# Attention phase rescheduled: LN1 statistics on VectorE, D-term on GpSimd, fp16 normalised tiles, and loads and transposes redistributed over SP and ACT

A Trainium2 kernel in raw Bass for eight cores, reviewed for correctness before it was run.

## The reference

~~~python
import numpy as np
import jax
import jax.numpy as jnp
def _softmax(x, axis=-1):
    return jax.nn.softmax(x, axis=axis)
def _gelu(x):
    return jax.nn.gelu(x, approximate=True)
def _silu(x):
    return jax.nn.silu(x)
def _sigmoid(x):
    return jax.nn.sigmoid(x)
def _layernorm(x, axis=-1, eps=1e-5):
    m = jnp.mean(x, axis=axis, keepdims=True)
    v = jnp.var(x, axis=axis, keepdims=True)
    return (x - m) / jnp.sqrt(v + eps)
def _scatter_add(tgt, idx, src, axis=0):
    return tgt.at[idx].add(src)
def _segment_sum(src, seg, n):
    return jax.ops.segment_sum(src, seg, n)
kernel_name = 'mk_seq_preln_d1_jaxref_2048_65b3bd'
def setup_inputs(seed: int = 0):
    np.random.seed(seed)
    _w = jnp.asarray
    def _L0_attn_setup():
        import jax, jax.numpy as jnp
        import numpy as np
        BATCH, SEQ, D_MODEL, D_STATE = (4, 4096, 2048, 1024)
        key = jax.random.key(seed)
        kx, kb, kc = jax.random.split(key, 3)
        x = jax.random.normal(kx, (BATCH, SEQ, D_MODEL), dtype=jnp.float32)
        B = jax.random.normal(kb, (D_STATE, D_MODEL), dtype=jnp.float32) * 0.01
        C = jax.random.normal(kc, (D_MODEL, D_STATE), dtype=jnp.float32) * 0.01
        D = jnp.zeros((D_MODEL,), dtype=jnp.float32)
        return {'x': x, 'B': B, 'C': C, 'D': D}
    _L0_attn_in = _L0_attn_setup()
    def _L0_ffn_setup():
        import jax, jax.numpy as jnp
        import numpy as np
        DIM = 2048
        HID = 5632
        ZERO_POINT = 128.0
        def _qlinear(x, wq, scale):
            W = (wq.astype(jnp.float32) - ZERO_POINT) * scale[:, None]
            return jnp.einsum('bsd,hd->bsh', x, W)
        key = jax.random.key(seed)
        ks = jax.random.split(key, 7)
        B, S = (4, 2048)
        sg = jax.random.uniform(ks[1], (HID,)) * (0.02 / np.sqrt(DIM)) + 0.0001
        su = jax.random.uniform(ks[3], (HID,)) * (0.02 / np.sqrt(DIM)) + 0.0001
        sd = jax.random.uniform(ks[5], (DIM,)) * (0.02 / np.sqrt(HID)) + 0.0001
        return {'x': jax.random.normal(ks[0], (B, S, DIM), dtype=jnp.float32), 'wq_gate': jax.random.randint(ks[2], (HID, DIM), 0, 256, dtype=jnp.int32), 's_gate': sg, 'wq_up': jax.random.randint(ks[4], (HID, DIM), 0, 256, dtype=jnp.int32), 's_up': su, 'wq_down': jax.random.randint(ks[6], (DIM, HID), 0, 256, dtype=jnp.int32), 's_down': sd}
    _L0_ffn_in = _L0_ffn_setup()
    _d = {
        "L0_attn_x": _L0_attn_in["x"],
        "L0_attn_B": _L0_attn_in["B"],
        "L0_attn_C": _L0_attn_in["C"],
        "L0_attn_D": _L0_attn_in["D"],
        "L0_ffn_wq_gate": _L0_ffn_in["wq_gate"],
        "L0_ffn_s_gate": _L0_ffn_in["s_gate"],
        "L0_ffn_wq_up": _L0_ffn_in["wq_up"],
        "L0_ffn_s_up": _L0_ffn_in["s_up"],
        "L0_ffn_wq_down": _L0_ffn_in["wq_down"],
        "L0_ffn_s_down": _L0_ffn_in["s_down"],
    }
    _x0 = _d["L0_attn_x"]
    _d["L0_attn_x"] = jax.random.normal(jax.random.fold_in(jax.random.key(seed), 1), (16, 2048, 2048), dtype=_x0.dtype)
    del _x0
    return _d
def reference(L0_attn_x, L0_attn_B, L0_attn_C, L0_attn_D, L0_ffn_wq_gate, L0_ffn_s_gate, L0_ffn_wq_up, L0_ffn_s_up, L0_ffn_wq_down, L0_ffn_s_down):
    def _L0_attn_ref(x, B, C, D):
        import jax, jax.numpy as jnp
        import numpy as np
        BATCH, SEQ, D_MODEL, D_STATE = (4, 4096, 2048, 1024)
        state = jnp.tanh(jnp.einsum('bsd,nd->bsn', x, B))
        return jnp.einsum('bsn,dn->bsd', state, C) + D * x
    def _L0_ffn_ref(x, wq_gate, s_gate, wq_up, s_up, wq_down, s_down):
        import jax, jax.numpy as jnp
        import numpy as np
        DIM = 2048
        HID = 5632
        ZERO_POINT = 128.0
        def _qlinear(x, wq, scale):
            W = (wq.astype(jnp.float32) - ZERO_POINT) * scale[:, None]
            return jnp.einsum('bsd,hd->bsh', x, W)
        gate = _qlinear(x, wq_gate, s_gate)
        gate = jax.nn.silu(gate)
        up = _qlinear(x, wq_up, s_up)
        return _qlinear(gate * up, wq_down, s_down)
    x = L0_attn_x
    x = x + _L0_attn_ref(_layernorm(x, axis=-1), L0_attn_B, L0_attn_C, L0_attn_D)
    x = x + _L0_ffn_ref(_layernorm(x, axis=-1), L0_ffn_wq_gate, L0_ffn_s_gate, L0_ffn_wq_up, L0_ffn_s_up, L0_ffn_wq_down, L0_ffn_s_down)
    return x
~~~

## The kernel before

This version passed the check below.

~~~python
import numpy as np
import ml_dtypes
import concourse.bass as bass
import concourse.mybir as mybir
from concourse.bass_utils import run_bass_kernel_spmd
from contextlib import ExitStack
F32 = mybir.dt.float32
BF16 = mybir.dt.bfloat16
FP16 = mybir.dt.float16
I32 = mybir.dt.int32
AF = mybir.ActivationFunctionType
ALU = mybir.AluOpType
NCORE = 8
TOK = 4096
D = 2048
NST = 1024
HID = 5632
DC = D // 128
NCH = NST // 128
HC = HID // 128
SL = 4
NBLK = TOK // 512
NT = TOK // 128
PT = 1024
NPASS = TOK // PT
GT = PT // 128
NW = 2 * HC + SL * 11
NX = 10
NRING = 6
NLQ = 3
NX1 = 12
NTMP = 4
EPS = 1e-5
class Lane:
    def __init__(self, sem):
        self.sem = sem
        self.n = 0
class Stream:
    def __init__(self, sem):
        self.sem = sem
        self.n = 0
        self.ops = []
        self.passed = {}
    def wait(self, *tokens):
        for t in tokens:
            if t is None:
                continue
            sem, value = t
            if self.passed.get(sem.name, 0) >= value:
                continue
            self.passed[sem.name] = value
            self.ops.append(lambda e, s=sem, v=value: e.wait_ge(s, v))
    def do(self, fn, *tokens, mark=True):
        self.wait(*tokens)
        if not mark:
            self.ops.append(fn)
            return None
        self.n += 1
        self.ops.append(lambda e, f=fn: f(e).then_inc(self.sem, 1))
        return (self.sem, self.n)
    def dma(self, lane, fn, *tokens):
        self.wait(*tokens)
        lane.n += 16
        self.ops.append(lambda e, f=fn: f(e).then_inc(lane.sem, 16))
        return (lane.sem, lane.n)
    def run(self, engine):
        for op in self.ops:
            op(engine)
def build_nc():
    nc = bass.Bass("TRN2", target_bir_lowering=False)
    xin = nc.dram_tensor("xin", [TOK, D], F32, kind="ExternalInput").ap()
    wgi = nc.dram_tensor("wgi", [HC, 128, D], I32, kind="ExternalInput").ap()
    wui = nc.dram_tensor("wui", [HC, 128, D], I32, kind="ExternalInput").ap()
    wdi = nc.dram_tensor("wdi", [SL * 11, 128, D], I32, kind="ExternalInput").ap()
    bmi = nc.dram_tensor("bmi", [NCH, 128, D], F32, kind="ExternalInput").ap()
    cmi = nc.dram_tensor("cmi", [SL, 2, 128, D], F32, kind="ExternalInput").ap()
    sgc = nc.dram_tensor("sgc", [128, HC], F32, kind="ExternalInput").ap()
    suc = nc.dram_tensor("suc", [128, HC], F32, kind="ExternalInput").ap()
    sdb = nc.dram_tensor("sdb", [SL, 128, 512], F32, kind="ExternalInput").ap()
    dbc = nc.dram_tensor("dbc", [128, D], F32, kind="ExternalInput").ap()
    out = nc.dram_tensor("out", [TOK, D], F32, kind="ExternalOutput").ap()
    gu_img = nc.dram_tensor("gu_img", [2 * HC, 128, D], FP16, kind="Internal").ap()
    d_img = nc.dram_tensor("d_img", [SL * 11, 128, D], BF16, kind="Internal").ap()
    x1_d = nc.dram_tensor("x1_d", [TOK, D], F32, kind="Internal").ap()
    h2_d = nc.dram_tensor("h2_d", [TOK, D], FP16, kind="Internal").ap()
    with ExitStack() as ctx:
        E = ctx.enter_context
        SGC = E(nc.sbuf_tensor("SGC", [128, HC], F32))
        SUC = E(nc.sbuf_tensor("SUC", [128, HC], F32))
        NEGH = E(nc.sbuf_tensor("NEGH", [128, 1], F32))
        S1T = E(nc.sbuf_tensor("S1T", [128, 12], F32))
        S2T = E(nc.sbuf_tensor("S2T", [128, 12], F32))
        MEANT = E(nc.sbuf_tensor("MEANT", [128, 12], F32))
        MSQT = E(nc.sbuf_tensor("MSQT", [128, 12], F32))
        VART = E(nc.sbuf_tensor("VART", [128, 12], F32))
        RSTDT = E(nc.sbuf_tensor("RSTDT", [128, 12], F32))
        NMRT = E(nc.sbuf_tensor("NMRT", [128, 12], F32))
        S1P = E(nc.sbuf_tensor("S1P", [128, 4, SL], F32))
        S1J = E(nc.sbuf_tensor("S1J", [128, SL], F32))
        BNS = E(nc.sbuf_tensor("BNS", [128, 2, 4, 6], F32))
        BNA = E(nc.sbuf_tensor("BNA", [128, 2, 2], F32))
        with ExitStack() as actx:
            A = actx.enter_context
            WB = A(nc.sbuf_tensor("WB", [128, NCH, DC, 128], BF16))
            WC = A(nc.sbuf_tensor("WC", [128, SL, NCH, 512], BF16))
            SFM = A(nc.sbuf_tensor("SFM", [128, NCH, 512], BF16))
            DBC = A(nc.sbuf_tensor("DBC", [128, D], F32))
            TD = [A(nc.sbuf_tensor(f"TD{i}", [128, 512], F32)) for i in range(2)]
            HTM = [A(nc.sbuf_tensor(f"HTM{i}", [128, D], BF16)) for i in range(4)]
            H2T = [A(nc.sbuf_tensor(f"H2T{i}", [128, D], FP16)) for i in range(2)]
            XT = [None] * NX
            for i in (8, 9, 0, 1, 2, 3, 4, 5, 6, 7):
                XT[i] = A(nc.sbuf_tensor(f"XT{i}", [128, D], F32))
            HFM1 = A(nc.sbuf_tensor("HFM1", [128, DC, 512], BF16))
        with ExitStack() as sctx:
            BST = [sctx.enter_context(nc.sbuf_tensor(f"BSTP{i}", [128, 8 * 1024], F32))
                   for i in range(1)]
            BST = [sctx.enter_context(nc.sbuf_tensor(f"BST{i}", [128, D], F32))
                   for i in range(4)]
        HFM2 = E(nc.sbuf_tensor("HFM2", [128, DC, PT], FP16))
        GFM = E(nc.sbuf_tensor("GFM", [128, HC, PT], BF16))
        X1S = [E(nc.sbuf_tensor(f"X1S{i}", [128, 512], F32)) for i in range(NX1)]
        TMP = [E(nc.sbuf_tensor(f"TMP{i}", [128, 512], F32)) for i in range(NTMP)]
        SDP = [E(nc.sbuf_tensor(f"SDP{i}", [128, 512], F32)) for i in range(2)]
        LQ = [E(nc.sbuf_tensor(f"LQ{i}", [128, D], I32)) for i in range(NLQ)]
        RING = [E(nc.sbuf_tensor(f"RING{i}", [128, D], BF16)) for i in range(NRING)]
        PS = E(nc.psum_tensor("PS", [128, 8, 512], F32))
        def lane(name):
            return Lane(E(nc.semaphore(name)))
        SP = Stream(E(nc.semaphore("SP_DONE")))
        ACT = Stream(E(nc.semaphore("ACT_DONE")))
        DVE = Stream(E(nc.semaphore("DVE_DONE")))
        POOL = Stream(E(nc.semaphore("POOL_DONE")))
        PE = Stream(E(nc.semaphore("PE_DONE")))
        L_X = [lane(f"L_X{i}") for i in range(NX)]
        L_BST = [lane(f"L_BST{i}") for i in range(4)]
        L_CON = [lane(f"L_CON{i}") for i in range(3)]
        L_X1W = [lane(f"L_X1W{i}") for i in range(NX)]
        L_H2W = [lane(f"L_H2W{i}") for i in range(2)]
        L_TP = [lane(f"L_TP{i}") for i in range(4)]
        L_TPH = [lane(f"L_TPH{i}") for i in range(GT)]
        L_LQ = [lane(f"L_LQ{i}") for i in range(NLQ)]
        L_RING = [lane(f"L_RING{i}") for i in range(NRING)]
        L_IMG = [lane(f"L_IMG{i}") for i in range(NRING)]
        L_X1 = [lane(f"L_X1_{i}") for i in range(NX1)]
        L_OUT = [lane(f"L_OUT{i}") for i in range(NX1)]
        L_SD = [lane(f"L_SD{i}") for i in range(2)]
        block = E(nc.Block())
        bank_free = [None] * 8
        x_loaded = {}
        x1_stored = {}
        h2_stored = {}
        ln2_applied = {}
        tp_done = [None] * 4
        ln1_applied = {}
        ln1_rstd = {}
        dterm_done = {}
        b_cast = {}
        c_cast = {}
        mm_b_last = {}
        mm_c_last = {}
        def load_x(gi):
            s = gi % NX
            x_loaded[gi] = ACT.dma(
                L_X[s], lambda e: e.dma_start(out=XT[s][:], in_=xin[gi * 128:(gi + 1) * 128, :]),
                x1_stored.get(gi - NX), ln2_applied.get(gi - NX))
        def var_to_rstd(col, after):
            t = DVE.do(lambda e: e.tensor_scalar(
                MEANT[:, col:col + 1], S1T[:, col:col + 1], 1.0 / D, None, ALU.mult), *after)
            t = DVE.do(lambda e: e.tensor_scalar(
                MSQT[:, col:col + 1], MEANT[:, col:col + 1], MEANT[:, col:col + 1], -EPS,
                ALU.mult, ALU.add), t)
            t = DVE.do(lambda e: e.scalar_tensor_tensor(
                VART[:, col:col + 1], S2T[:, col:col + 1], 1.0 / D, MSQT[:, col:col + 1],
                ALU.mult, ALU.subtract), t)
            return POOL.do(lambda e: e.tensor_tensor(
                RSTDT[:, col:col + 1], VART[:, col:col + 1], NEGH[:], ALU.pow), t, negh)
        ln1_tok = {}
        def ln1_sum(gi):
            t, s = gi % 4, gi % NX
            ln1_tok[gi, 1] = ACT.do(lambda e: e.activation(
                HTM[t][:], XT[s][:], AF.Copy, accum_out=S1T[:, gi % 8:gi % 8 + 1]),
                x_loaded[gi], tp_done[t], dterm_done.get(gi - 4))
        def ln1_square(gi):
            t, s = gi % 4, gi % NX
            ln1_tok[gi, 2] = ACT.do(lambda e: e.activation(
                HTM[t][:], XT[s][:], AF.Square, accum_out=S2T[:, gi % 8:gi % 8 + 1]), ln1_tok[gi, 1])
        def ln1_stats(gi):
            t = gi % 4
            ln1_rstd[gi] = var_to_rstd(gi % 8, [ln1_tok[gi, 1], ln1_tok[gi, 2]])
        def ln1_nmr(gi):
            t = gi % 4
            ln1_tok[gi, 3] = DVE.do(lambda e: e.scalar_tensor_tensor(
                NMRT[:, gi % 8:gi % 8 + 1], MEANT[:, gi % 8:gi % 8 + 1], -1.0, RSTDT[:, gi % 8:gi % 8 + 1],
                ALU.mult, ALU.mult), ln1_rstd[gi])
        def ln1_apply(gi):
            t, s = gi % 4, gi % NX
            ln1_applied[gi] = ACT.do(lambda e: e.activation(
                HTM[t][:], XT[s][:], AF.Identity, bias=NMRT[:, gi % 8:gi % 8 + 1],
                scale=RSTDT[:, gi % 8:gi % 8 + 1]), ln1_rstd[gi], ln1_tok[gi, 3])
        def ln1_on_dve(gi):
            t, s, j = gi % 4, gi % NX, gi // 2
            for c in range(4):
                tok = DVE.do(lambda e, c=c: e.bn_stats(
                    BNS[:, j, c, :], XT[s][:, c * 512:(c + 1) * 512]), x_loaded[gi])
            tok = DVE.do(lambda e: e.bn_aggr(BNA[:, j, :], BNS[:, j, :, :]), tok)
            DVE.do(lambda e: e.tensor_scalar(
                MEANT[:, gi % 8:gi % 8 + 1], BNA[:, j, 0:1], 1.0, None, ALU.mult), tok)
            tok = DVE.do(lambda e: e.tensor_scalar(
                VART[:, gi % 8:gi % 8 + 1], BNA[:, j, 1:2], EPS, None, ALU.add), tok)
            ln1_rstd[gi] = POOL.do(lambda e: e.tensor_tensor(
                RSTDT[:, gi % 8:gi % 8 + 1], VART[:, gi % 8:gi % 8 + 1], NEGH[:], ALU.pow), tok, negh)
            ln1_applied[gi] = DVE.do(lambda e: e.tensor_scalar(
                HTM[t][:], XT[s][:], MEANT[:, gi % 8:gi % 8 + 1], RSTDT[:, gi % 8:gi % 8 + 1],
                ALU.subtract, ALU.mult), ln1_rstd[gi], tok)
        def transpose_h1(gi):
            t = gi % 4
            tp_done[t] = SP.dma(
                L_TP[t], lambda e: e.dma_start(
                    out=HFM1[:, :, t * 128:(t + 1) * 128], in_=HTM[t][:], transpose=True),
                ln1_applied[gi], mm_b_last.get(gi // 4 - 1))
        td = [None, None]
        def dterm(gi):
            t, s = gi % 4, gi % NX
            q = [slice(c * 512, (c + 1) * 512) for c in range(4)]
            def part(c):
                return DVE.do(lambda e: e.scalar_tensor_tensor(
                    TD[c % 2][:], XT[s][:, q[c]], MEANT[:, gi % 8:gi % 8 + 1], DBC[:, q[c]],
                    ALU.subtract, ALU.mult), ln1_applied[gi], ln1_rstd[gi], dbc_loaded, td[c % 2])
            def add(c, tok):
                td[c % 2] = DVE.do(lambda e: e.scalar_tensor_tensor(
                    XT[s][:, q[c]], TD[c % 2][:], RSTDT[:, gi % 8:gi % 8 + 1], XT[s][:, q[c]],
                    ALU.mult, ALU.add), tok)
            tok = part(0)
            for c in range(4):
                nxt = part(c + 1) if c < 3 else None
                add(c, tok)
                tok = nxt
            dterm_done[gi] = (DVE.sem, DVE.n)
        def tanh(b, n, mm):
            tok = ACT.do(lambda e: e.activation(
                SFM[:, n, :], PS[:, n % 4, :], AF.Tanh), mm, mm_c_last.get(b - 1))
            bank_free[n % 4] = tok
            return tok
        def mm_b(b, n):
            tok = None
            PE.wait(bank_free[n % 4], b_cast.get(n), *tp_done)
            for c in range(DC):
                tok = PE.do(lambda e, c=c: e.matmul(
                    PS[:, n % 4, :], WB[:, n, c, :], HFM1[:, c, :],
                    start=(c == 0), stop=(c == DC - 1)), mark=(c == DC - 1))
            mm_b_last[b] = tok
            return tok
        def mm_c(b, g, s, m, tanhs):
            bank = 4 + m % 4
            PE.wait(bank_free[bank])
            for n in range(NCH):
                PE.wait(tanhs[n], c_cast.get((s, n // 4)))
                tok = PE.do(lambda e, n=n: e.matmul(
                    PS[:, bank, :], SFM[:, n, g * 128:(g + 1) * 128], WC[:, s, n, :],
                    start=(n == 0), stop=(n == NCH - 1)), mark=(n == NCH - 1))
            mm_c_last[b] = tok
            return tok
        def evac_c(b, g, s, m, mm):
            bank, slot = 4 + m % 4, (4 * b + g) % NX
            tok = DVE.do(lambda e: e.scalar_tensor_tensor(
                XT[slot][:, s * 512:(s + 1) * 512], PS[:, bank, :], 1.0,
                XT[slot][:, s * 512:(s + 1) * 512], ALU.mult, ALU.add,
                accum_out=S1P[:, g, s:s + 1]), mm, dterm_done[4 * b + g])
            bank_free[bank] = tok
            return tok
        ln2_tok = {}
        def ln2_square(b, g, ev):
            gi = 4 * b + g
            ln2_tok[gi, 2] = ACT.do(lambda e: e.activation(
                H2T[g % 2][:], XT[gi % NX][:], AF.Square, accum_out=S2T[:, 8 + g:9 + g]),
                ev, h2_stored.get(gi - 2))
        def ln2_stats(b, g):
            gi = 4 * b + g
            tok = DVE.do(lambda e: e.tensor_scalar(
                S1J[:], S1P[:, g, :], 1.0, 0.0, ALU.mult, ALU.add,
                accum_out=S1T[:, 8 + g:9 + g]), (DVE.sem, DVE.n))
            ln2_tok[gi, 3] = var_to_rstd(8 + g, [tok, ln2_tok[gi, 2]])
        def ln2_apply(b, g):
            gi = 4 * b + g
            i = 8 + g
            ln2_applied[gi] = DVE.do(lambda e: e.tensor_scalar(
                H2T[g % 2][:], XT[gi % NX][:], MEANT[:, i:i + 1], RSTDT[:, i:i + 1],
                ALU.subtract, ALU.mult), ln2_tok[gi, 3])
        def store_x1(b, g, ev):
            gi = 4 * b + g
            x1_stored[gi] = SP.dma(
                L_X1W[gi % NX], lambda e: e.dma_start(
                    out=x1_d[gi * 128:(gi + 1) * 128, :], in_=XT[gi % NX][:]), ev)
        def store_h2(b, g):
            gi = 4 * b + g
            h2_stored[gi] = SP.dma(
                L_H2W[g % 2], lambda e: e.dma_start(
                    out=h2_d[gi * 128:(gi + 1) * 128, :], in_=H2T[g % 2][:]), ln2_applied[gi])
        w_ready = {}
        w_done = {}
        w_img = {}
        lq_dq = {}
        lq_loaded = {}
        f_free = {}
        def is_gu(k):
            return k < 2 * HC
        def w_view(w):
            r = RING[w % NRING][:]
            return r.bitcast(FP16) if is_gu(w % NW) else r
        def load_lq(i):
            src = (wui if i % 2 else wgi)[i // 2] if is_gu(i) else wdi[i - 2 * HC]
            lq_loaded[i] = SP.dma(
                L_LQ[i % NLQ], lambda e: e.dma_start(out=LQ[i % NLQ][:], in_=src),
                lq_dq.get(i - NLQ), *f_free.get(("lq", i), ()))
        def dequant(i):
            dst = w_view(i)
            lq_dq[i] = DVE.do(lambda e: e.tensor_scalar(
                dst, LQ[i % NLQ][:], -128.0, None, ALU.add),
                lq_loaded[i], w_done.get(i - NRING), w_img.get(i - NRING),
                *f_free.get(("ring", i), ()))
            w_ready[i] = lq_dq[i]
            img = gu_img[i] if is_gu(i) else d_img[i - 2 * HC]
            w_img[i] = POOL.dma(
                L_IMG[i % NRING], lambda e: e.dma_start(out=img, in_=dst), lq_dq[i])
        def load_w(w):
            k = w % NW
            img = gu_img[k] if is_gu(k) else d_img[k - 2 * HC]
            dst = w_view(w)
            w_ready[w] = SP.dma(
                L_RING[w % NRING], lambda e: e.dma_start(out=dst, in_=img),
                w_done.get(w - NRING), w_img.get(w - NRING), w_img[k])
        def get_weight(w):
            if w >= NPASS * NW:
                return
            if w < NW:
                dequant(w)
                if w + NLQ < NW:
                    load_lq(w + NLQ)
            else:
                load_w(w)
        hf_ready = [None] * GT
        def load_h2(p):
            for g in range(GT):
                gi = GT * p + g
                hf_ready[g] = SP.dma(
                    L_TPH[g], lambda e, g=g, gi=gi: e.dma_start(
                        out=HFM2[:, :, g * 128:(g + 1) * 128],
                        in_=h2_d[gi * 128:(gi + 1) * 128, :], transpose=True),
                    h2_stored[gi], *f_free[("hfm", p)])
        x1_ready = {}
        x1_out = {}
        def load_x1(e_):
            if e_ >= NPASS * SL * GT:
                return
            p, s, g = e_ // (SL * GT), (e_ // GT) % SL, e_ % GT
            gi = GT * p + g
            x1_ready[e_] = ACT.dma(
                L_X1[e_ % NX1], lambda e: e.dma_start(
                    out=X1S[e_ % NX1][:],
                    in_=x1_d[gi * 128:(gi + 1) * 128, s * 512:(s + 1) * 512]),
                x1_stored[gi], x1_out.get(e_ - NX1), *f_free.get(("x1", e_), ()))
        sd_ready = {}
        sd_used = {}
        def load_sd(i):
            if i >= NPASS * SL:
                return
            sd_ready[i] = ACT.dma(
                L_SD[i % 2], lambda e: e.dma_start(out=SDP[i % 2][:], in_=sdb[i % SL]),
                sd_used.get(i - 2), *f_free.get(("x1", 0), ()))
        negh = POOL.do(lambda e: e.memset(NEGH[:], -0.5))
        for gi in range(4):
            load_x(gi)
        stage = [BST[0], BST[1], BST[2], BST[3], XT[8], XT[9], XT[6], XT[7]]
        stage_lane = [L_BST[0], L_BST[1], L_BST[2], L_BST[3], L_X[8], L_X[9], L_X[6], L_X[7]]
        b_loaded = {}
        for n in range(NCH):
            b_loaded[n] = ACT.dma(stage_lane[n], lambda e, n=n: e.dma_start(
                out=stage[n][:], in_=bmi[n]))
        load_x(4)
        load_x(5)
        dbc_loaded = ACT.dma(L_CON[0], lambda e: e.dma_start(out=DBC[:], in_=dbc))
        ACT.dma(L_CON[1], lambda e: e.dma_start(out=SGC[:], in_=sgc))
        ACT.dma(L_CON[2], lambda e: e.dma_start(out=SUC[:], in_=suc))
        sg_loaded = (L_CON[1].sem, 16)
        su_loaded = (L_CON[2].sem, 16)
        def cast_b(n):
            b_cast[n] = DVE.do(lambda e: e.tensor_copy(
                WB[:, n, :, :], stage[n][:].rearrange("p (c m) -> p c m", c=DC)), b_loaded[n])
        ln1_sum(0)
        ln1_square(0)
        ln1_stats(0)
        ln1_nmr(0)
        ln1_apply(0)
        transpose_h1(0)
        ln1_on_dve(1)
        transpose_h1(1)
        ln1_sum(2)
        ln1_square(2)
        ln1_on_dve(3)
        ln1_stats(2)
        ln1_nmr(2)
        ln1_apply(2)
        transpose_h1(2)
        transpose_h1(3)
        for n in range(NCH):
            cast_b(n)
        for gi in (6, 7):
            ACT.wait(b_cast[gi])
            load_x(gi)
        for i in range(2 * SL):
            s, h = i // 2, i % 2
            stg = 8 + i % 2
            tok = ACT.dma(L_X[stg], lambda e, s=s, h=h, stg=stg: e.dma_start(
                out=XT[stg][:], in_=cmi[s, h]),
                b_cast[4 + i] if i < 2 else c_cast[(i - 2) // 2, (i - 2) % 2])
            c_cast[s, h] = POOL.do(lambda e, s=s, h=h, stg=stg: e.tensor_copy(
                WC[:, s, 4 * h:4 * h + 4, :],
                XT[stg][:].rearrange("p (n m) -> p n m", n=4)), tok, b_cast[3])
        def x_loads(b, ts):
            if b >= NBLK:
                return
            for t in ts:
                gi = 4 * b + t
                if gi not in x_loaded:
                    if gi < NX:
                        ACT.wait(*c_cast.values())
                    load_x(gi)
        for b in range(NBLK):
            nb = b + 1
            more = nb < NBLK
            nxt = [4 * nb + t for t in range(4)]
            x_loads(nb, (0, 1, 2, 3))
            tanhs = [None] * NCH
            def act_piece(n):
                if not more:
                    return
                if n == 0:
                    ln1_sum(nxt[0])
                    ln1_square(nxt[0])
                elif n == 1:
                    ln1_sum(nxt[1])
                elif n == 2:
                    ln1_square(nxt[1])
                elif n == 3:
                    ln1_apply(nxt[0])
                elif n == 4:
                    ln1_sum(nxt[2])
                elif n == 5:
                    ln1_square(nxt[2])
                elif n == 6:
                    ln1_apply(nxt[1])
                else:
                    ln1_sum(nxt[3])
            for n in range(NCH):
                if n == 3 and more:
                    ln1_stats(nxt[0])
                    dterm(4 * b)
                    ln1_nmr(nxt[0])
                    dterm(4 * b + 1)
                if n == 6 and more:
                    ln1_stats(nxt[1])
                    dterm(4 * b + 2)
                    ln1_nmr(nxt[1])
                    dterm(4 * b + 3)
                act_piece(n)
                tanhs[n] = tanh(b, n, mm_b(b, n))
            if not more:
                for t in range(4):
                    dterm(4 * b + t)
                for w in range(NLQ):
                    f_free["lq", w] = [x1_stored[4 * b - 1 - t] for t in range(6)] + [
                        ln2_applied[4 * b - 1]]
                    f_free["ring", w] = f_free["lq", w] + [mm_b_last[b]]
                    f_free["ring", w + NLQ] = [mm_b_last[b]]
                    load_lq(w)
            if more:
                ln1_square(nxt[3])
                ln1_stats(nxt[2])
                ln1_nmr(nxt[2])
                ln1_apply(nxt[2])
                ln1_stats(nxt[3])
                ln1_nmr(nxt[3])
                ln1_apply(nxt[3])
                for t in range(4):
                    transpose_h1(nxt[t])
            else:
                f_free["hfm", 0] = [mm_b_last[b]]
                load_h2(0)
            order = [(g, s) for s in range(SL) for g in range(4)] if b == 0 else \
                    [(g, s) for g in range(4) for s in range(SL)]
            tile_ev = {}
            stage_of = {}
            def ln2_step(g):
                i = stage_of.get(g, 0)
                if i == 0:
                    if g >= 2 and stage_of.get(g - 2, 0) < 3:
                        return
                    ln2_square(b, g, tile_ev[g])
                elif i == 1:
                    ln2_stats(b, g)
                else:
                    ln2_apply(b, g)
                    store_h2(b, g)
                stage_of[g] = i + 1
            for m, (g, s) in enumerate(order):
                mm = mm_c(b, g, s, m, tanhs)
                ev = evac_c(b, g, s, m, mm)
                if b > 0 and g > 0 and s < 2:
                    ln2_step(g - 1)
                if s == SL - 1:
                    tile_ev[g] = ev
                    store_x1(b, g, ev)
                    if b > 0:
                        ln2_step(g)
                if not more and m in (5, 7, 9):
                    get_weight((m - 5) // 2)
            for g in range(4):
                while g in tile_ev and stage_of.get(g, 0) < 3:
                    ln2_step(g)
        for w in range(NLQ, NRING):
            get_weight(w)
        a_done = [x1_stored[gi] for gi in range(NT - NX, NT)] + [
            h2_stored[NT - 1], h2_stored[NT - 2], ln2_applied[NT - 1]]
        f_free["x1", 0] = a_done
        silu_tok = {}
        gmul_tok = {}
        mm_dn = {}
        for p in range(NPASS):
            for k in range(NW):
                w = NW * p + k
                wt = w_view(w)
                if is_gu(k):
                    hc, up = k // 2, k % 2
                    for h in range(2):
                        bank = (hc % 2) * 4 + 2 * up + h
                        PE.wait(w_ready[w], bank_free[bank], *hf_ready[4 * h:4 * h + 4])
                        for c in range(DC):
                            tok = PE.do(lambda e, c=c, h=h, bank=bank, wt=wt: e.matmul(
                                PS[:, bank, :], wt[:, c * 128:(c + 1) * 128],
                                HFM2[:, c, h * 512:(h + 1) * 512],
                                start=(c == 0), stop=(c == DC - 1)), mark=(c == DC - 1))
                        col = slice(h * 512, (h + 1) * 512)
                        if not up:
                            if p == 0 and hc == 0:
                                ACT.wait(sg_loaded, *a_done)
                            silu_tok[hc, h] = ACT.do(
                                lambda e, hc=hc, bank=bank, col=col: e.activation(
                                    GFM[:, hc, col], PS[:, bank, :], AF.Silu,
                                    scale=SGC[:, hc:hc + 1]), tok, mm_dn.get(p - 1))
                            bank_free[bank] = silu_tok[hc, h]
                        else:
                            gmul_tok[hc, h] = DVE.do(
                                lambda e, hc=hc, bank=bank, col=col: e.scalar_tensor_tensor(
                                    GFM[:, hc, col], PS[:, bank, :], SUC[:, hc:hc + 1],
                                    GFM[:, hc, col], ALU.mult, ALU.mult),
                                tok, silu_tok[hc, h], su_loaded)
                            bank_free[bank] = gmul_tok[hc, h]
                    w_done[w] = tok
                    get_weight(w + NRING)
                    if p == 0 and k == 16:
                        for e_ in range(NX1):
                            load_x1(e_)
                        load_sd(0)
                        load_sd(1)
                    if k == 2 * HC - 1 and p + 1 < NPASS:
                        f_free["hfm", p + 1] = [tok]
                        load_h2(p + 1)
                    continue
                s, j = (k - 2 * HC) // 11, (k - 2 * HC) % 11
                sid = SL * p + s
                for g in range(GT):
                    if j == 0:
                        PE.wait(bank_free[g])
                    PE.wait(w_ready[w])
                    for q in range(4):
                        hc = 4 * j + q
                        PE.wait(gmul_tok[hc, g // 4])
                        tok = PE.do(lambda e, g=g, q=q, hc=hc, wt=wt: e.matmul(
                            PS[:, g, :], GFM[:, hc, g * 128:(g + 1) * 128],
                            wt[:, q * 512:(q + 1) * 512],
                            start=(hc == 0), stop=(hc == HC - 1)), mark=(q == 3))
                    if j == 10:
                        e_ = GT * sid + g
                        bank_free[g] = DVE.do(lambda e, g=g, e_=e_, sid=sid: e.tensor_tensor(
                            TMP[e_ % NTMP][:], PS[:, g, :], SDP[sid % 2][:], ALU.mult),
                            tok, sd_ready[sid], f_free.get(("tmp", e_ - NTMP)))
                        tadd = POOL.do(lambda e, e_=e_: e.tensor_tensor(
                            X1S[e_ % NX1][:], TMP[e_ % NTMP][:], X1S[e_ % NX1][:], ALU.add),
                            bank_free[g], x1_ready[e_])
                        f_free["tmp", e_] = tadd
                        gi = GT * p + g
                        x1_out[e_] = ACT.dma(
                            L_OUT[e_ % NX1], lambda e, e_=e_, gi=gi, s=s: e.dma_start(
                                out=out[gi * 128:(gi + 1) * 128, s * 512:(s + 1) * 512],
                                in_=X1S[e_ % NX1][:]), tadd)
                w_done[w] = tok
                mm_dn[p] = tok
                get_weight(w + NRING)
                if j == 10:
                    sd_used[sid] = bank_free[GT - 1]
                    load_sd(sid + 2)
                    for i in range(GT):
                        load_x1(GT * sid + NX1 + i)
        ACT.wait(*[(L_OUT[i].sem, L_OUT[i].n) for i in range(NX1)])
        @block.sync
        def _(sync):
            SP.run(sync)
        @block.scalar
        def _(scalar):
            ACT.run(scalar)
        @block.vector
        def _(vector):
            DVE.run(vector)
        @block.gpsimd
        def _(gpsimd):
            POOL.run(gpsimd)
        @block.tensor
        def _(tensor):
            PE.run(tensor)
        return nc
def kernel(L0_attn_x, L0_attn_B, L0_attn_C, L0_attn_D,
           L0_ffn_wq_gate, L0_ffn_s_gate, L0_ffn_wq_up, L0_ffn_s_up,
           L0_ffn_wq_down, L0_ffn_s_down):
    x = np.asarray(L0_attn_x, dtype=np.float32).reshape(NCORE * TOK, D)
    B = np.ascontiguousarray(np.asarray(L0_attn_B, dtype=np.float32))
    C = np.ascontiguousarray(np.asarray(L0_attn_C, dtype=np.float32))
    Dv = np.asarray(L0_attn_D, dtype=np.float32)
    wg = np.ascontiguousarray(np.asarray(L0_ffn_wq_gate, dtype=np.int32))
    wu = np.ascontiguousarray(np.asarray(L0_ffn_wq_up, dtype=np.int32))
    wd = np.ascontiguousarray(np.asarray(L0_ffn_wq_down, dtype=np.int32))
    sg = np.asarray(L0_ffn_s_gate, dtype=np.float32)
    su = np.asarray(L0_ffn_s_up, dtype=np.float32)
    sd = np.asarray(L0_ffn_s_down, dtype=np.float32)
    sgc = np.ascontiguousarray(sg.reshape(HC, 128).T)
    suc = np.ascontiguousarray(su.reshape(HC, 128).T)
    sdb = np.ascontiguousarray(np.broadcast_to(sd.reshape(SL, 1, 512), (SL, 128, 512)))
    dbc = np.ascontiguousarray(np.broadcast_to(Dv.reshape(1, D), (128, D)))
    wgi = np.ascontiguousarray(
        wg.reshape(HC, 128, DC, 128).transpose(0, 3, 2, 1).reshape(HC, 128, D))
    wui = np.ascontiguousarray(
        wu.reshape(HC, 128, DC, 128).transpose(0, 3, 2, 1).reshape(HC, 128, D))
    wdi = np.ascontiguousarray(
        wd.reshape(SL, 512, 11, 4, 128).transpose(0, 2, 4, 3, 1).reshape(SL * 11, 128, D))
    bmi = np.ascontiguousarray(
        B.reshape(NCH, 128, DC, 128).transpose(0, 3, 2, 1).reshape(NCH, 128, D))
    cmi = np.ascontiguousarray(
        C.reshape(SL, 512, 2, 4, 128).transpose(0, 2, 4, 3, 1).reshape(SL, 2, 128, D))
    nc = build_nc()
    common = dict(wgi=wgi, wui=wui, wdi=wdi, bmi=bmi, cmi=cmi, sgc=sgc, suc=suc,
                  sdb=sdb, dbc=dbc)
    in_maps = [dict(xin=np.ascontiguousarray(x[i * TOK:(i + 1) * TOK]), **common)
               for i in range(NCORE)]
    res = run_bass_kernel_spmd(nc, in_maps, core_ids=list(range(NCORE)))
    outs = [res.results[i]["out"] for i in range(NCORE)]
    return np.concatenate(outs, axis=0).reshape(16, 2048, 2048).astype(np.float32)
~~~

## The change

The change moves all first-layernorm statistics to `bn_stats`/`bn_aggr` on VectorE, so for the first layernorm ScalarE performs only the normalising pass. The D-term moves to GpSimd and reuses the normalised tile `HTM`, which is now fp16 together with `HFM1`. Input tiles are prefetched two blocks ahead, the casts of C move to VectorE and are interleaved with block 0's output matmuls, and start-up DMAs are spread over SP and ACT.

~~~diff
--- before.py
+++ after.py
@@ -96,8 +96,9 @@
         RSTDT = E(nc.sbuf_tensor("RSTDT", [128, 12], F32))
         NMRT = E(nc.sbuf_tensor("NMRT", [128, 12], F32))
         S1P = E(nc.sbuf_tensor("S1P", [128, 4, SL], F32))
         S1J = E(nc.sbuf_tensor("S1J", [128, SL], F32))
+        NMT = E(nc.sbuf_tensor("NMT", [128, 12], F32))
         BNS = E(nc.sbuf_tensor("BNS", [128, 2, 4, 6], F32))
         BNA = E(nc.sbuf_tensor("BNA", [128, 2, 2], F32))
         with ExitStack() as actx:
             A = actx.enter_context
@@ -105,14 +106,14 @@
             WC = A(nc.sbuf_tensor("WC", [128, SL, NCH, 512], BF16))
             SFM = A(nc.sbuf_tensor("SFM", [128, NCH, 512], BF16))
             DBC = A(nc.sbuf_tensor("DBC", [128, D], F32))
             TD = [A(nc.sbuf_tensor(f"TD{i}", [128, 512], F32)) for i in range(2)]
-            HTM = [A(nc.sbuf_tensor(f"HTM{i}", [128, D], BF16)) for i in range(4)]
+            HTM = [A(nc.sbuf_tensor(f"HTM{i}", [128, D], FP16)) for i in range(4)]
             H2T = [A(nc.sbuf_tensor(f"H2T{i}", [128, D], FP16)) for i in range(2)]
             XT = [None] * NX
             for i in (8, 9, 0, 1, 2, 3, 4, 5, 6, 7):
                 XT[i] = A(nc.sbuf_tensor(f"XT{i}", [128, D], F32))
-            HFM1 = A(nc.sbuf_tensor("HFM1", [128, DC, 512], BF16))
+            HFM1 = A(nc.sbuf_tensor("HFM1", [128, DC, 512], FP16))
         with ExitStack() as sctx:
             BST = [sctx.enter_context(nc.sbuf_tensor(f"BSTP{i}", [128, 8 * 1024], F32))
                    for i in range(1)]
             BST = [sctx.enter_context(nc.sbuf_tensor(f"BST{i}", [128, D], F32))
@@ -158,86 +159,59 @@
         b_cast = {}
         c_cast = {}
         mm_b_last = {}
         mm_c_last = {}
-        def load_x(gi):
+        def load_x(gi, queue):
             s = gi % NX
-            x_loaded[gi] = ACT.dma(
+            x_loaded[gi] = queue.dma(
                 L_X[s], lambda e: e.dma_start(out=XT[s][:], in_=xin[gi * 128:(gi + 1) * 128, :]),
                 x1_stored.get(gi - NX), ln2_applied.get(gi - NX))
-        def var_to_rstd(col, after):
-            t = DVE.do(lambda e: e.tensor_scalar(
-                MEANT[:, col:col + 1], S1T[:, col:col + 1], 1.0 / D, None, ALU.mult), *after)
-            t = DVE.do(lambda e: e.tensor_scalar(
-                MSQT[:, col:col + 1], MEANT[:, col:col + 1], MEANT[:, col:col + 1], -EPS,
-                ALU.mult, ALU.add), t)
-            t = DVE.do(lambda e: e.scalar_tensor_tensor(
-                VART[:, col:col + 1], S2T[:, col:col + 1], 1.0 / D, MSQT[:, col:col + 1],
-                ALU.mult, ALU.subtract), t)
-            return POOL.do(lambda e: e.tensor_tensor(
-                RSTDT[:, col:col + 1], VART[:, col:col + 1], NEGH[:], ALU.pow), t, negh)
-        ln1_tok = {}
-        def ln1_sum(gi):
-            t, s = gi % 4, gi % NX
-            ln1_tok[gi, 1] = ACT.do(lambda e: e.activation(
-                HTM[t][:], XT[s][:], AF.Copy, accum_out=S1T[:, gi % 8:gi % 8 + 1]),
-                x_loaded[gi], tp_done[t], dterm_done.get(gi - 4))
-        def ln1_square(gi):
-            t, s = gi % 4, gi % NX
-            ln1_tok[gi, 2] = ACT.do(lambda e: e.activation(
-                HTM[t][:], XT[s][:], AF.Square, accum_out=S2T[:, gi % 8:gi % 8 + 1]), ln1_tok[gi, 1])
         def ln1_stats(gi):
-            t = gi % 4
-            ln1_rstd[gi] = var_to_rstd(gi % 8, [ln1_tok[gi, 1], ln1_tok[gi, 2]])
-        def ln1_nmr(gi):
-            t = gi % 4
-            ln1_tok[gi, 3] = DVE.do(lambda e: e.scalar_tensor_tensor(
-                NMRT[:, gi % 8:gi % 8 + 1], MEANT[:, gi % 8:gi % 8 + 1], -1.0, RSTDT[:, gi % 8:gi % 8 + 1],
-                ALU.mult, ALU.mult), ln1_rstd[gi])
-        def ln1_apply(gi):
-            t, s = gi % 4, gi % NX
-            ln1_applied[gi] = ACT.do(lambda e: e.activation(
-                HTM[t][:], XT[s][:], AF.Identity, bias=NMRT[:, gi % 8:gi % 8 + 1],
-                scale=RSTDT[:, gi % 8:gi % 8 + 1]), ln1_rstd[gi], ln1_tok[gi, 3])
-        def ln1_on_dve(gi):
-            t, s, j = gi % 4, gi % NX, gi // 2
+            t, s, j = gi % 8, gi % NX, gi % 2
             for c in range(4):
                 tok = DVE.do(lambda e, c=c: e.bn_stats(
-                    BNS[:, j, c, :], XT[s][:, c * 512:(c + 1) * 512]), x_loaded[gi])
+                    BNS[:, j, c, :], XT[s][:, c * 512:(c + 1) * 512]),
+                    x_loaded[gi], ln1_mv.get(gi - 2))
             tok = DVE.do(lambda e: e.bn_aggr(BNA[:, j, :], BNS[:, j, :, :]), tok)
             DVE.do(lambda e: e.tensor_scalar(
-                MEANT[:, gi % 8:gi % 8 + 1], BNA[:, j, 0:1], 1.0, None, ALU.mult), tok)
-            tok = DVE.do(lambda e: e.tensor_scalar(
-                VART[:, gi % 8:gi % 8 + 1], BNA[:, j, 1:2], EPS, None, ALU.add), tok)
-            ln1_rstd[gi] = POOL.do(lambda e: e.tensor_tensor(
-                RSTDT[:, gi % 8:gi % 8 + 1], VART[:, gi % 8:gi % 8 + 1], NEGH[:], ALU.pow), tok, negh)
-            ln1_applied[gi] = DVE.do(lambda e: e.tensor_scalar(
-                HTM[t][:], XT[s][:], MEANT[:, gi % 8:gi % 8 + 1], RSTDT[:, gi % 8:gi % 8 + 1],
-                ALU.subtract, ALU.mult), ln1_rstd[gi], tok)
-        def transpose_h1(gi):
+                NMT[:, t:t + 1], BNA[:, j, 0:1], -1.0, None, ALU.mult), tok)
+            ln1_mv[gi] = DVE.do(lambda e: e.tensor_scalar(
+                VART[:, t:t + 1], BNA[:, j, 1:2], EPS, None, ALU.add), tok)
+            tok = POOL.do(lambda e: e.tensor_tensor(
+                RSTDT[:, t:t + 1], VART[:, t:t + 1], NEGH[:], ALU.pow), ln1_mv[gi], negh)
+            ln1_nmr[gi] = POOL.do(lambda e: e.tensor_tensor(
+                NMRT[:, t:t + 1], NMT[:, t:t + 1], RSTDT[:, t:t + 1], ALU.mult), tok)
+        ln1_mv = {}
+        ln1_nmr = {}
+        def ln1_apply(gi):
+            t, s, i = gi % 8, gi % NX, gi % 4
+            ln1_applied[gi] = ACT.do(lambda e: e.activation(
+                HTM[i][:], XT[s][:], AF.Identity, bias=NMRT[:, t:t + 1],
+                scale=RSTDT[:, t:t + 1]), ln1_nmr[gi], tp_done[i], dterm_done.get(gi - 4))
+        def transpose_h1(gi, queue):
             t = gi % 4
-            tp_done[t] = SP.dma(
+            tp_done[t] = queue.dma(
                 L_TP[t], lambda e: e.dma_start(
                     out=HFM1[:, :, t * 128:(t + 1) * 128], in_=HTM[t][:], transpose=True),
                 ln1_applied[gi], mm_b_last.get(gi // 4 - 1))
         td = [None, None]
-        def dterm(gi):
+        def dterm_steps(gi):
             t, s = gi % 4, gi % NX
             q = [slice(c * 512, (c + 1) * 512) for c in range(4)]
+            part_tok = {}
             def part(c):
-                return DVE.do(lambda e: e.scalar_tensor_tensor(
-                    TD[c % 2][:], XT[s][:, q[c]], MEANT[:, gi % 8:gi % 8 + 1], DBC[:, q[c]],
-                    ALU.subtract, ALU.mult), ln1_applied[gi], ln1_rstd[gi], dbc_loaded, td[c % 2])
-            def add(c, tok):
-                td[c % 2] = DVE.do(lambda e: e.scalar_tensor_tensor(
-                    XT[s][:, q[c]], TD[c % 2][:], RSTDT[:, gi % 8:gi % 8 + 1], XT[s][:, q[c]],
-                    ALU.mult, ALU.add), tok)
-            tok = part(0)
-            for c in range(4):
-                nxt = part(c + 1) if c < 3 else None
-                add(c, tok)
-                tok = nxt
-            dterm_done[gi] = (DVE.sem, DVE.n)
+                part_tok[c] = POOL.do(lambda e: e.tensor_tensor(
+                    TD[c % 2][:], HTM[t][:, q[c]], DBC[:, q[c]], ALU.mult),
+                    ln1_applied[gi], dbc_loaded, td[c % 2])
+            def add(c):
+                td[c % 2] = POOL.do(lambda e: e.tensor_tensor(
+                    XT[s][:, q[c]], XT[s][:, q[c]], TD[c % 2][:], ALU.add), part_tok[c])
+                dterm_done[gi] = td[c % 2]
+            return [lambda: (part(0), part(1)), lambda: (add(0), part(2)),
+                    lambda: (add(1), part(3)), lambda: (add(2), add(3))]
+        def dterm(gi):
+            for step in dterm_steps(gi):
+                step()
         def tanh(b, n, mm):
             tok = ACT.do(lambda e: e.activation(
                 SFM[:, n, :], PS[:, n % 4, :], AF.Tanh), mm, mm_c_last.get(b - 1))
             bank_free[n % 4] = tok
@@ -268,8 +242,18 @@
                 XT[slot][:, s * 512:(s + 1) * 512], ALU.mult, ALU.add,
                 accum_out=S1P[:, g, s:s + 1]), mm, dterm_done[4 * b + g])
             bank_free[bank] = tok
             return tok
+        def var_to_rstd(col, after):
+            t = DVE.do(lambda e: e.tensor_scalar(
+                MEANT[:, col:col + 1], S1T[:, col:col + 1], 1.0 / D, None, ALU.mult), *after)
+            t = DVE.do(lambda e: e.tensor_scalar(
+                MSQT[:, col:col + 1], MEANT[:, col:col + 1], MEANT[:, col:col + 1], -EPS,
+                ALU.mult, ALU.add), t)
+            t = DVE.do(lambda e: e.scalar_tensor_tensor(
+                VART[:, col:col + 1], S2T[:, col:col + 1], 1.0 / D, MSQT[:, col:col + 1],
+                ALU.mult, ALU.subtract), t)
+            return t
         ln2_tok = {}
         def ln2_square(b, g, ev):
             gi = 4 * b + g
             ln2_tok[gi, 2] = ACT.do(lambda e: e.activation(
@@ -279,9 +263,13 @@
             gi = 4 * b + g
             tok = DVE.do(lambda e: e.tensor_scalar(
                 S1J[:], S1P[:, g, :], 1.0, 0.0, ALU.mult, ALU.add,
                 accum_out=S1T[:, 8 + g:9 + g]), (DVE.sem, DVE.n))
-            ln2_tok[gi, 3] = var_to_rstd(8 + g, [tok, ln2_tok[gi, 2]])
+            ln2_tok[gi, 1] = var_to_rstd(8 + g, [tok, ln2_tok[gi, 2]])
+        def ln2_rstd(b, g):
+            i = 8 + g
+            ln2_tok[4 * b + g, 3] = POOL.do(lambda e: e.tensor_tensor(
+                RSTDT[:, i:i + 1], VART[:, i:i + 1], NEGH[:], ALU.pow), ln2_tok[4 * b + g, 1], negh)
         def ln2_apply(b, g):
             gi = 4 * b + g
             i = 8 + g
             ln2_applied[gi] = DVE.do(lambda e: e.tensor_scalar(
@@ -368,123 +356,98 @@
             sd_ready[i] = ACT.dma(
                 L_SD[i % 2], lambda e: e.dma_start(out=SDP[i % 2][:], in_=sdb[i % SL]),
                 sd_used.get(i - 2), *f_free.get(("x1", 0), ()))
         negh = POOL.do(lambda e: e.memset(NEGH[:], -0.5))
-        for gi in range(4):
-            load_x(gi)
         stage = [BST[0], BST[1], BST[2], BST[3], XT[8], XT[9], XT[6], XT[7]]
         stage_lane = [L_BST[0], L_BST[1], L_BST[2], L_BST[3], L_X[8], L_X[9], L_X[6], L_X[7]]
         b_loaded = {}
-        for n in range(NCH):
-            b_loaded[n] = ACT.dma(stage_lane[n], lambda e, n=n: e.dma_start(
-                out=stage[n][:], in_=bmi[n]))
-        load_x(4)
-        load_x(5)
-        dbc_loaded = ACT.dma(L_CON[0], lambda e: e.dma_start(out=DBC[:], in_=dbc))
+        def load_b(n):
+            b_loaded[n] = SP.dma(stage_lane[n], lambda e: e.dma_start(out=stage[n][:], in_=bmi[n]))
+        def cast_b(n):
+            b_cast[n] = DVE.do(lambda e: e.tensor_copy(
+                WB[:, n, :, :], stage[n][:].rearrange("p (c m) -> p c m", c=DC)), b_loaded[n])
+        load_x(0, SP)
+        load_x(1, SP)
+        load_b(0)
+        load_x(2, SP)
+        load_x(3, SP)
+        dbc_loaded = SP.dma(L_CON[0], lambda e: e.dma_start(out=DBC[:], in_=dbc))
+        for n in range(1, NCH):
+            load_b(n)
+        load_x(4, SP)
+        load_x(5, SP)
+        for t in range(2):
+            ln1_stats(t)
+        cast_b(0)
+        for t in range(2, 4):
+            ln1_stats(t)
+        for t in range(4):
+            ln1_apply(t)
+            transpose_h1(t, ACT)
+        for t in range(4):
+            dterm(t)
+        for n in range(1, NCH):
+            cast_b(n)
+        for gi in (6, 7):
+            SP.wait(b_cast[gi])
+            load_x(gi, SP)
+        c_loaded = {}
+        def load_c(i):
+            s, h, stg = i // 2, i % 2, 8 + i % 2
+            c_loaded[i] = SP.dma(
+                L_X[stg], lambda e: e.dma_start(out=XT[stg][:], in_=cmi[s, h]),
+                b_cast[4 + i] if i < 2 else c_cast[(i - 2) // 2, (i - 2) % 2])
+        def cast_c(i):
+            s, h, stg = i // 2, i % 2, 8 + i % 2
+            c_cast[s, h] = DVE.do(lambda e: e.tensor_copy(
+                WC[:, s, 4 * h:4 * h + 4, :],
+                XT[stg][:].rearrange("p (n m) -> p n m", n=4)), c_loaded[i], b_cast[3])
         ACT.dma(L_CON[1], lambda e: e.dma_start(out=SGC[:], in_=sgc))
         ACT.dma(L_CON[2], lambda e: e.dma_start(out=SUC[:], in_=suc))
         sg_loaded = (L_CON[1].sem, 16)
         su_loaded = (L_CON[2].sem, 16)
-        def cast_b(n):
-            b_cast[n] = DVE.do(lambda e: e.tensor_copy(
-                WB[:, n, :, :], stage[n][:].rearrange("p (c m) -> p c m", c=DC)), b_loaded[n])
-        ln1_sum(0)
-        ln1_square(0)
-        ln1_stats(0)
-        ln1_nmr(0)
-        ln1_apply(0)
-        transpose_h1(0)
-        ln1_on_dve(1)
-        transpose_h1(1)
-        ln1_sum(2)
-        ln1_square(2)
-        ln1_on_dve(3)
-        ln1_stats(2)
-        ln1_nmr(2)
-        ln1_apply(2)
-        transpose_h1(2)
-        transpose_h1(3)
-        for n in range(NCH):
-            cast_b(n)
-        for gi in (6, 7):
-            ACT.wait(b_cast[gi])
-            load_x(gi)
-        for i in range(2 * SL):
-            s, h = i // 2, i % 2
-            stg = 8 + i % 2
-            tok = ACT.dma(L_X[stg], lambda e, s=s, h=h, stg=stg: e.dma_start(
-                out=XT[stg][:], in_=cmi[s, h]),
-                b_cast[4 + i] if i < 2 else c_cast[(i - 2) // 2, (i - 2) % 2])
-            c_cast[s, h] = POOL.do(lambda e, s=s, h=h, stg=stg: e.tensor_copy(
-                WC[:, s, 4 * h:4 * h + 4, :],
-                XT[stg][:].rearrange("p (n m) -> p n m", n=4)), tok, b_cast[3])
-        def x_loads(b, ts):
-            if b >= NBLK:
-                return
-            for t in ts:
-                gi = 4 * b + t
-                if gi not in x_loaded:
-                    if gi < NX:
-                        ACT.wait(*c_cast.values())
-                    load_x(gi)
         for b in range(NBLK):
             nb = b + 1
             more = nb < NBLK
             nxt = [4 * nb + t for t in range(4)]
-            x_loads(nb, (0, 1, 2, 3))
             tanhs = [None] * NCH
-            def act_piece(n):
-                if not more:
-                    return
-                if n == 0:
-                    ln1_sum(nxt[0])
-                    ln1_square(nxt[0])
-                elif n == 1:
-                    ln1_sum(nxt[1])
-                elif n == 2:
-                    ln1_square(nxt[1])
-                elif n == 3:
-                    ln1_apply(nxt[0])
-                elif n == 4:
-                    ln1_sum(nxt[2])
-                elif n == 5:
-                    ln1_square(nxt[2])
-                elif n == 6:
-                    ln1_apply(nxt[1])
-                else:
-                    ln1_sum(nxt[3])
+            pool_rest = []
+            if more:
+                for t in range(4):
+                    ln1_stats(nxt[t])
             for n in range(NCH):
-                if n == 3 and more:
-                    ln1_stats(nxt[0])
-                    dterm(4 * b)
-                    ln1_nmr(nxt[0])
-                    dterm(4 * b + 1)
-                if n == 6 and more:
-                    ln1_stats(nxt[1])
-                    dterm(4 * b + 2)
-                    ln1_nmr(nxt[1])
-                    dterm(4 * b + 3)
-                act_piece(n)
+                if more and n in (2, 4, 6):
+                    ln1_apply(nxt[n // 2 - 1])
                 tanhs[n] = tanh(b, n, mm_b(b, n))
-            if not more:
-                for t in range(4):
-                    dterm(4 * b + t)
+            if more:
+                ln1_apply(nxt[3])
+                dterm(nxt[0])
+                dterm(nxt[1])
+                pool_rest = dterm_steps(nxt[2]) + dterm_steps(nxt[3])
+            else:
                 for w in range(NLQ):
                     f_free["lq", w] = [x1_stored[4 * b - 1 - t] for t in range(6)] + [
                         ln2_applied[4 * b - 1]]
                     f_free["ring", w] = f_free["lq", w] + [mm_b_last[b]]
                     f_free["ring", w + NLQ] = [mm_b_last[b]]
                     load_lq(w)
-            if more:
-                ln1_square(nxt[3])
-                ln1_stats(nxt[2])
-                ln1_nmr(nxt[2])
-                ln1_apply(nxt[2])
-                ln1_stats(nxt[3])
-                ln1_nmr(nxt[3])
-                ln1_apply(nxt[3])
+            def load_ahead(t):
+                gi = 4 * (b + 2) + t
+                if gi < NT:
+                    load_x(gi, ACT)
+            if b == 0:
                 for t in range(4):
-                    transpose_h1(nxt[t])
+                    transpose_h1(nxt[t], ACT)
+                for i in range(2):
+                    load_c(i)
+                    cast_c(i)
+                load_c(2)
+                load_c(3)
+            elif more:
+                for t in range(4):
+                    transpose_h1(nxt[t], SP)
+                load_ahead(0)
+                load_ahead(1)
             else:
                 f_free["hfm", 0] = [mm_b_last[b]]
                 load_h2(0)
             order = [(g, s) for s in range(SL) for g in range(4)] if b == 0 else \
@@ -498,27 +461,44 @@
                         return
                     ln2_square(b, g, tile_ev[g])
                 elif i == 1:
                     ln2_stats(b, g)
+                    ln2_rstd(b, g)
                 else:
                     ln2_apply(b, g)
                     store_h2(b, g)
                 stage_of[g] = i + 1
             for m, (g, s) in enumerate(order):
+                if b == 0 and g == 0 and s + 1 < SL:
+                    for i in (2 * s + 2, 2 * s + 3):
+                        cast_c(i)
+                        if i + 2 < 2 * SL:
+                            load_c(i + 2)
                 mm = mm_c(b, g, s, m, tanhs)
                 ev = evac_c(b, g, s, m, mm)
-                if b > 0 and g > 0 and s < 2:
+                if b > 0 and g > 0 and s in (1, 3):
                     ln2_step(g - 1)
+                if m in (1, 2, 3, 5, 6, 7, 9, 11) and pool_rest:
+                    pool_rest.pop(0)()
                 if s == SL - 1:
                     tile_ev[g] = ev
                     store_x1(b, g, ev)
                     if b > 0:
                         ln2_step(g)
+                if b > 0 and m in (12, 15):
+                    load_ahead(2 + (m == 15))
                 if not more and m in (5, 7, 9):
                     get_weight((m - 5) // 2)
+            if b == 0:
+                ACT.wait(*c_cast.values())
+                load_ahead(0)
+                load_ahead(1)
             for g in range(4):
                 while g in tile_ev and stage_of.get(g, 0) < 3:
                     ln2_step(g)
+            if b == 0:
+                load_ahead(2)
+                load_ahead(3)
         for w in range(NLQ, NRING):
             get_weight(w)
         a_done = [x1_stored[gi] for gi in range(NT - NX, NT)] + [
             h2_stored[NT - 1], h2_stored[NT - 2], ln2_applied[NT - 1]]
~~~

## The check

The check is the build for the chip, then a run in the instruction-level simulator with its race detector on. The run must end, and the outputs must be finite and agree with the reference within bounds. The ways it can end:

A. it passes
B. a data race: two accesses to the same memory (SBUF, PSUM or DRAM) that nothing orders, a PSUM bank conflict among them
C. a semaphore race: a wait that different increments can meet, or an increment or clear that is not ordered with a wait and can change what the wait sees
D. deadlock or hang: instructions wait on each other for ever, whether the build finds the cycle, the simulator stops, or the run times out
E. NaN or inf turns up in an output or on the way
F. wrong values: finite, but they differ from the reference by more than the check allows
G. a read of memory that was never written or still holds another tile's data, or an access out of bounds
H. the build refuses the kernel: no space, an operand or instruction that the hardware rules do not allow, or a check of the builder such as low-precision accumulation
I. the chip stops the program with an error

## The review, before the run

**Deadlock.** Every wait uses a token returned by an op emitted earlier, and each stream runs in emission order. The graph therefore cannot contain a cycle. The remaining risk is a `.get()` that returns None because its producer is not emitted yet, which would drop a wait.

**XT slots (10).** In block b, `load_ahead(t)` loads tile 4b+8+t over tile 4b-2+t.
- For t=0,1 the old tiles belong to block b-1, whose stores and `ln2_apply` are all emitted.
- For t=2 at m=12, the old tile is 4b. Its store is emitted at m=3 and its apply at m=7 (square m=3, stats m=5, apply m=7).
- For t=3 at m=15, the store is at m=7 and the apply at m=11.
- In block 0, tiles 8 and 9 follow `ACT.wait(*c_cast.values())`, and tiles 10 and 11 follow the final LN2 loop.
- Tiles 8..31 are covered by b=0..5.

**Staging.** `load_b(4..7)` uses XT8, XT9, XT6, XT7.
- `SP.wait(b_cast[gi])` guards the reload of 6 and 7. `load_c` waits on `b_cast[4 + i]`, or on the cast two steps earlier.
- Up to the load of tile 8, L_X[8] counts 16, 32, 48, 64, 80, 96, and each increment follows the wait on the one before.
- WC aliases BST0..3, and `cast_c` waits on `b_cast[3]`.
- All eight casts are emitted before the `mm_c` that looks them up.

**HTM.** The writer is `ln1_apply(gi)`; the readers are the transpose and the GpSimd D-term of gi-4. It waits on `tp_done[i], dterm_done.get(gi - 4)`. The eight `pool_rest` steps meet eight values of m, so all are emitted within the block and `dterm_done` holds the last add.

**TD.** `part` waits on `td[c % 2]` and `add` waits on `part_tok[c]`, so GpSimd's own dependencies carry waits. `evac_c` waits on `dterm_done` before it touches XT.

**Statistics.**
- BNS/BNA have two slots, and `ln1_mv.get(gi - 2)` protects them. The NMT token, which is not kept, is covered because `ln1_mv` is the next VectorE increment.
- VART/NMT columns recur every 8 tiles. Before the rewrite, VectorE has run `evac_c` for the old tile, which waited on GpSimd past its pow and multiply.
- RSTDT/NMRT are rewritten by GpSimd after a D-term that waited on `ln1_applied` of the old tile.
- LN2 uses columns 8..11, with a wait each way between VectorE and GpSimd.

**HFM1 and transposes.** `mm_b_last.get(gi // 4 - 1)` exists for every later block, and PE waits on all `tp_done`. The Trainium skill's DMA page warns that two transposing streams in flight corrupt each other. ACT transposes tiles 0..7 and SP starts at tile 8. SP's first transpose waits on `mm_b_last[1]`, which follows PE's wait on ACT's transposes, so the streams never overlap. The L_TP increments are ordered the same way.

**FFN aliases.** Adding NMT shifts both phases equally. LQ lies on XT4..6 (tiles 24..26), RING0/1 on XT7 (tile 27) and RING2..5 on HFM1; the old release lists still match, since nothing is loaded after tile 31 in slot 1. GFM's first write waits on `a_done`, which reaches the D-term through the evacuations.

**PSUM.** `bank_free` handling and the bank split (0..3 and 4..7) are untouched.

**Space.** The large tensors take 208,896 bytes per partition in either phase. The small ones take about 1.2 KB with padding, giving roughly 210,100 of about 212,800.

**Numerics.** Bias is -mean·rstd and scale is rstd, with eps added before the pow. fp16 holds normalised values better than bf16. D is zero in the test inputs, and the formula is correct anyway.

**Least trusted place.** `WB` stays bf16 while `HFM1` becomes fp16, so `mm_b` mixes 16-bit operand types; the old kernel always paired equal types. The GpSimd multiply likewise mixes fp16 `HTM` with fp32 `DBC`. Both matmul operands are 2-byte floats accumulating into fp32 PSUM, and no rule on the pages forbids the pairing. This is the main chance of a build refusal.

Chances: A 86%, B 4%, C 1%, D 1%, E 1%, F 2%, G 1%, H 4%, I 0%.

Forecast: A

## The result

The version passed the check. It also gave the right result on a Trainium2 chip.

## Why

No cycle can form: each wait is for a semaphore value that operations emitted earlier reach, and each stream replays in emission order. The danger was a `.get()` reached before its producer was emitted. It would return None, and `if t is None: continue` would silently drop the wait.

**Input prefetch.** In block b, `load_ahead(t)` loads tile 4b+8+t into the slot of tile 4b-2+t, because `NX` is 10.
- For t=0 and 1 (b > 0) the old tile is in block b-1, whose stores and applies are already emitted. In block 0 these two loads take XT8 and XT9 and follow `ACT.wait(*c_cast.values())`.
- For t=2 (b > 0) the old tile is 4b. With `s in (1, 3)`, its square is emitted at m=3, its statistics at m=5 and its apply at m=7. The load comes at m=12.
- For t=3 the apply is at m=11 and the load at m=15.
- In block 0, LN2 runs after the m loop, and `load_ahead(2)` and `load_ahead(3)` follow it. Moved above that loop, they would find no `ln2_applied` for tiles 0 and 1, and nothing would keep the load from overwriting XT before LN2 had read it (not run).

**HTM.** The D-term now reads `HTM[t][:, q[c]]` on GpSimd, so the tile has two readers: the transpose and the D-term. The next write waits on both, through `tp_done[i], dterm_done.get(gi - 4)`. `pool_rest` holds eight steps, and `m in (1, 2, 3, 5, 6, 7, 9, 11)` has eight values, so the D-term token is final before the next block reads it. With seven values, the last step `(add(2), add(3))` would never be emitted. The wait would then stop at add(1), and two quarters of that tile would miss their D-term (not run).

**TD and XT.** `part` waits on `td[c % 2]` and `add` waits on `part_tok[c]`. `evac_c` waits on `dterm_done[4 * b + g]` before VectorE updates the tile that GpSimd changed.

**Statistics.** `ln1_mv.get(gi - 2)` protects the two BNS/BNA slots. A first-layernorm column (0 to 7) of VART or NMT recurs after eight tiles. By then VectorE has passed `evac_c` of the old tile, and so GpSimd's D-term, which lies behind its pow and multiply. The same columns of RSTDT and NMRT are rewritten only after a D-term that waited on the old `ln1_applied`.

**C staging.** `load_c` waits for the cast that last read its slot. At g == 0, casts 2s+2 and 2s+3 are emitted before `mm_c` of s, one column slice early. Were they emitted after the `mm_c` of the slice they feed, `c_cast.get((s, n // 4))` would be None (not run).

**Transposes.** The Trainium skill's DMA page says that two transposing streams in flight can silently corrupt each other. ACT transposes tiles 0 to 7 and SP starts at tile 8. SP's first transpose waits on `mm_b_last.get(gi // 4 - 1)`, here block 1's last matmul, and PE issued that after `PE.wait(bank_free[n % 4], b_cast.get(n), *tp_done)`.

**Aliases and dtypes.** HTM and HFM1 keep their size as fp16, so the FFN overlay keeps its relative offsets. NMT is allocated before both overlays and shifts them together. The build and both runs accepted bf16 `WB` against fp16 `HFM1`.

**Not settled.** `L0_attn_D` is zero, so these runs do not test the value of the D-term; only the code shows that it equals D times the normalised tile. No run with a wait left out shows which waits are essential.

## On a chip

The Trainium skill's DMA page describes silent corruption with an ok status when transposing streams from ACT and SP meet in flight. Here the code orders the two streams through `mm_b_last` and `tp_done`, and the chip run gave the right result.

## The review in hindsight

The forecast was right. The deciding step was the slot arithmetic: "tile 4b+8+t over tile 4b-2+t", followed by the emission points m=7 and m=11 for the applies against m=12 and m=15 for the loads. For the input prefetch, that closes the silent-None risk, which the opening paragraph rightly named as the one that remained. Counting eight `pool_rest` steps against eight values of m closed the HTM reuse in the same way.

There is one small gap. "LN2 uses columns 8..11, with a wait each way between VectorE and GpSimd" leaves out S2T, whose columns ScalarE writes in `ln2_square`. They are safe because that operation waits on `ev`, a VectorE token later than the previous block's read.

The least trusted place, bf16 weights against fp16 activations, could not be closed from the code. The build and the runs closed it.

## What to carry to other kernels

When hand-scheduled code looks up wait tokens with `.get()`, write down the step at which each token is emitted and the step at which it is looked up; a lookup that comes too early drops the wait without a message. When work moves to another engine, list the new readers of each buffer and check that the next writer waits for all of them. When DMA transposes are spread over two queues, find the chain that makes the later stream wait for the earlier one's completion. A term multiplied by zero in the inputs is not tested by them; check it by reading or with other inputs.
